# A change to a kernel

A Trainium2 kernel in raw Bass. Each change is traced through the code before it is run; then its result is given, and at the end why.

## The inputs

From the reference program:

~~~python
kernel_name = 'mk_flamingo_gated_d1_seqx_r4_c52ec3'
~~~

The reference program's inputs, by name, type and shape:

~~~text
x: float32 [32, 128, 256]
ctx_1024: float32 [32, 128, 256]
g_xattn: float32 [1]
g_ffn: float32 [1]
L0_xattn_wq_w: float32 [256, 256]
L0_xattn_wq_b: float32 [256]
L0_xattn_wk_w: float32 [256, 256]
L0_xattn_wk_b: float32 [256]
L0_xattn_wv_w: float32 [256, 256]
L0_xattn_wv_b: float32 [256]
L0_xattn_fo_w: float32 [256, 256]
L0_xattn_fo_b: float32 [256]
L0_ffn_weight: float32 [256, 256]
~~~

## The kernel

This version passes the check below. Parts that the changes do not touch are left out, as marked.

~~~python
from contextlib import ExitStack
import concourse.bass as bass
from concourse import mybir
F32 = mybir.dt.float32
F32R = mybir.dt.float32r
ALU = mybir.AluOpType
ACT = mybir.ActivationFunctionType
AX_X = mybir.AxisListType.X
P = 128
HEADS = 16
GROUP = 4
MASKED = -1e30
LN_EPS = 1e-5
TERNARY_EPS = 1e-5
LAG = dict(ln1=0, turn=1, project=5, score=13, value=14, out=20, x1t=21, ffn=22)
CHUNKS = ((0, 1), (2, 3), (4,), (5,))
FIRST = LAG["score"]
AHEAD = 2
C_AHEAD = 2
SLOTS = 26
FREE = 16
SHARED = (*range(14, 27), 28)
ROOMY = 24
TWIN = 27
SLOW = 26
def gated_block(nc, x, ctx, g_xattn, g_ffn, wq, bq, wk, bk, wv, bv, wo, bo, wf, out, q_dram, k_dram, v_dram,
                attn_dram):
    B, L, D = x.shape
    HD = D // HEADS
    KC = D // P
    NT = B
    NG = NT // GROUP
    N = GROUP * L
    SQ = 4
    R = N // 8
    HV = HD + 1
    assert L == P and D == KC * P and HD == 16 and HEADS == 16 and NT % GROUP == 0 and R == 64
    STEPS = NT + LAG["ffn"] + 1
    OPENED = FIRST - LAG["turn"]
    with ExitStack() as es:
        def sb(name, shape, dt=F32):
            return es.enter_context(nc.sbuf_tensor(name, shape, dt))
        def ps(name):
            return es.enter_context(nc.psum_tensor(name, [P, 512], F32))
        def sem(name):
            return es.enter_context(nc.semaphore(name))
        def sems(name, n):
            return [sem(f"{name}{i}") for i in range(n)]
        x_all = sb("x_all", [P, SLOTS, D])
        c_in = sb("c_in", [P, 4, D])
        xn = sb("xn", [P, 4, D])
        xc_t = sb("xc_t", [P, 2, 2, 2 * KC, N], F32R)
        x1_t = sb("x1_t", [P, 2, 2, KC * L], F32R)
        nat = sb("nat", [P, 6, N])
        q_z = sb("q_z", [P, 2, 2, HEADS, R])
        k_z = sb("k_z", [P, 2, GROUP, HEADS, R])
        v_z = sb("v_z", [P, 2, GROUP, HV, R])
        shifted = sb("shifted", [P, 2, 256])
        probs_t = sb("probs_t", [P, 2, 16, 2, HEADS])
        row_max = sb("row_max", [P, 16])
        recip = sb("recip", [P, 16])
        attn = sb("attn", [P, 256])
        attn_t = sb("attn_t", [P, 2, HEADS, R])
        attn_in = sb("attn_in", [P, 2, KC, N])
        stats1 = sb("stats1", [P, 8, 6])
        mv1 = sb("mv1", [P, 8, 2])
        var1 = sb("var1", [P, 8])
        rstd1 = sb("rstd1", [P, 8])
        mr1 = sb("mr1", [P, 8])
        base1 = sb("base1", [P, 8])
        stats2 = sb("stats2", [P, 2, 6])
        mv2 = sb("mv2", [P, 2, 2])
        var2 = sb("var2", [P, 2])
        rstd2 = sb("rstd2", [P, 2])
        gain2 = sb("gain2", [P, 8])
        neg_half = sb("neg_half", [P, 4])
        ident = sb("ident", [P, P])
        in_class = sb("in_class", [P, 8])
        is_low = sb("is_low", [P, 1])
        half_bias = sb("half_bias", [P, 2])
        wq_t = sb("wq_t", [P, 2, KC, D], F32R)
        wk_t = sb("wk_t", [P, 2, KC, D], F32R)
        wv_t = sb("wv_t", [P, 2, KC, D], F32R)
        wo_t = sb("wo_t", [P, KC * D])
        wf_t = sb("wf_t", [P, KC * D], F32R)
        wt = sb("wt", [P, KC * D])
        bo_gated = sb("bo_gated", [P, D])
        bias_col = sb("bias_col", [P, 3 * KC])
        gates = sb("gates", [P, 2])
        gates_t = sb("gates_t", [P, 2])
        scal = sb("scal", [P, 8])
        p_tr = ps("p_tr")
        p_proj = [ps("p_proj0"), ps("p_proj1")]
        p_score = ps("p_score")
        p_tx = ps("p_tx")
        p_value = ps("p_value")
        p_out = ps("p_out")
        p_ffn = ps("p_ffn")
        p_turn = p_tx[:, 0:256]
        p_abs = p_score[:, 256:257]
        w_loaded = sems("w_loaded", 5)
        bias_loaded = [sem("k_bias_loaded"), sem("v_bias_loaded"), sem("q_bias_loaded")]
        gates_loaded = sem("gates_loaded")
        x_loaded = sems("x_loaded", 8)
        c_loaded = sems("c_loaded", 4)
        y_stored = sems("y_stored", 4)
        nat_written = [sem("k_written"), sem("v_written"), sem("q_written")]
        q_stacked = sems("q_stacked", 2)
        k_stacked = sems("k_stacked", 2)
        v_stacked = sems("v_stacked", 2)
        attn_written = sem("attn_written")
        attn_loaded = sems("attn_loaded", 2)
        q_zeroed = sem("q_zeroed")
        k_zeroed = sems("k_zeroed", 2)
        v_zeroed = sems("v_zeroed", 2)
        v_ones = sems("v_ones", 2)
        const_ready = sem("const_ready")
        ones_ready = sem("ones_ready")
        q_bias_scaled = sem("q_bias_scaled")
        is_low_ready = sem("is_low_ready")
        masks_ready = sem("masks_ready")
        warmed = sem("warmed")
        wo_ordered = sem("wo_ordered")
        w_transposed = sem("w_transposed")
        w_hi = sem("w_hi")
        abs_summed = sem("abs_summed")
        abs_total = sem("abs_total")
        setup_chain = sem("setup_chain")
        w_ready = sem("w_ready")
        wf_ready = sem("wf_ready")
        gates_tanh = sem("gates_tanh")
        bo_ready = sem("bo_ready")
        stats1_done = sem("stats1_done")
        mv1_done = sem("mv1_done")
        var1_done = sem("var1_done")
        rstd1_done = sem("rstd1_done")
        mr1_done = sem("mr1_done")
        base1_done = sem("base1_done")
        stats2_done = sem("stats2_done")
        mv2_done = sem("mv2_done")
        var2_done = sem("var2_done")
        rstd2_done = sem("rstd2_done")
        gain2_done = sem("gain2_done")
        mean_ready = sem("mean_ready")
        wt_ready = sem("wt_ready")
        wt_meant = sem("wt_meant")
        xn_ready = sem("xn_ready")
# ... lines 148 to 152 left out
        projected = sem("projected")
        nat_ready = sem("nat_ready")
        scored = sem("scored")
        max_done = sem("max_done")
        shift_done = sem("shift_done")
        probs_turned = sem("probs_turned")
        exp_done = sem("exp_done")
        value_done = sem("value_done")
        recip_done = sem("recip_done")
        attn_kept = sem("attn_kept")
        attn_turned = sem("attn_turned")
        out_done = sem("out_done")
        x1_ready = sem("x1_ready")
        x1_turned = sem("x1_turned")
        x1_hi = sem("x1_hi")
        x1_lo = sem("x1_lo")
        ffn_done = sem("ffn_done")
        y_ready = sem("y_ready")
        y_scaled = sem("y_scaled")
        y_added = sem("y_added")
        weights = [wk, wv, wq, wo, wf]
        w_raw = [attn_t[:, i // 2, 8 * (i % 2):8 * (i % 2) + 8, :].rearrange("p i r -> p (i r)").rearrange(
            "p (c d) -> p c d", c=KC) for i in range(4)]
        w_raw.append(attn_in[:, 0, 0, :].rearrange("p (c d) -> p c d", c=KC))
        wo_raw = attn_in[:, 0, 1, :].rearrange("p (c d) -> p c d", c=KC)
        w_bank = [p_out, p_ffn, p_value, p_out, p_ffn]
        bo_row = attn
        y_part = xn[:, 0:2, :]
        mean_row = attn_in[:, 1, 0, 0:P]
        ones_f = shifted[:, 0, 0:P]
        q_scale = float(HD) ** -0.5
        KINDS = ((wk_t, 1.0, KC, True), (wv_t, 1.0, KC, False), (wq_t, q_scale, 0, True))
        PAIRS = (("c", 0), ("c", 2), ("c", 4), ("x", 0), ("x", 2), ("c", 6), ("x", 4), ("x", 6))
        PLACES = ((0, 0), (0, 1), (0, 2), (0, 3), (0, 4), (0, 5), (1, 0), (1, 1), (1, 2), (1, 3), (1, 4), (1, 5))
        def place(g, c):
            return PLACES.index((g, c)) if g < 2 else 6 * g + c
        def pair_bank(j):
            return (p_tr, p_score, p_tx)[j % 3]
        def tr_bank(t):
            return {8: p_tx, 10: p_value, 11: p_out}.get(t, p_tr)
        def turns(t):
            return 1 + PAIRS.index(("x", t // 2 * 2)) if t < 8 else t + 1
        def c_turns(t):
            return 1 + PAIRS.index(("c", t // 2 * 2)) if t < 8 else t + 1
        def head_minor(w):
            return w.rearrange("p (c i d) -> p c d i", c=KC, i=HEADS)
        def scratch(dram, g):
            if dram is attn_dram:
                return dram[g:g + 1, :, :].rearrange("a p m -> (a p m)")
            n = NT // 2 // NG
            return dram[n * g:n * g + n, :, :, :].rearrange("a m p r -> (a m p r)")
        def chunk_rows(dram, g, c):
            return scratch(dram, g).rearrange("(k c p r) -> c p k r", k=8, c=KC, r=R)[c, :, :, :]
        def class_rows(dram, g, first, n):
            return scratch(dram, g).rearrange("(n f) -> n f", n=P)[first:first + n, :]
        def row(g, u, sq, x, s2):
            return 16 * sq + 8 * x + 4 * s2 + u if g < NG - 1 else 16 * u + 4 * sq + 2 * x + s2
        def x1t_bank(o):
            if o < FREE:
                return p_tx[:, 256:512]
            return p_score[:, 0:256] if o >= TWIN and o % 2 == 1 else p_proj[0][:, 0:256]
        def x1_at(o, part):
            if o < ROOMY:
                return x1_t[:, o % 2, part, :]
            return xc_t[:, 0, 0, o % 4, part * KC * L:(part + 1) * KC * L]
        def ffn_bank(f):
            return (p_proj[1] if f >= FREE and f % 2 == 1 else p_ffn)[:, 0:D]
        def x1t_of(s):
            o = at(s, "x1t")
            if o is None or o == NT - 1:
                return ()
            return (NT - 2, NT - 1) if o == NT - 2 else (o,)
        def biased(s):
            return max(0, min(NT, s - 1, s - 14 if s < 20 else 6 + 2 * (s - 19)))
        def wait_y(engine, f):
            if f in SHARED:
                engine.wait_ge(y_added, SHARED.index(f) + 1)
            else:
                engine.wait_ge(y_ready, f + 1 - sum(1 for n in SHARED if n < f))
        def wait_products(engine, f):
            if f in SHARED:
                engine.wait_ge(y_scaled, SHARED.index(f) + 1)
            else:
                wait_y(engine, f)
        def at(s, stage):
            n = s - LAG[stage]
            if stage in ("x1t", "ffn") and n >= SLOW:
                n = n - 1 if n > SLOW else NT
            return n if 0 <= n < NT else None
        def begun(s, stage):
            return max(0, min(NT, s - LAG[stage] + 1))
        block = es.enter_context(nc.Block())
        @block.sync
        def _(sp):
            def load_x(t):
                if t >= 8:
                    sp.wait_ge(xn_ready, t - 7)
                if t >= SLOTS:
                    sp.wait_ge(y_stored[(t - SLOTS) % 4], 16 * ((t - SLOTS) // 4 + 1))
                sp.dma_start(x_all[:, t % SLOTS, :], x[t, :, :]).then_inc(x_loaded[t % 8], 16)
            def load_c(t):
                if t >= 4:
                    sp.wait_ge(xc_turned, c_turns(t - 4))
                sp.dma_start(c_in[:, t % 4, :], ctx[t, :, :]).then_inc(c_loaded[t % 4], 16)
            def load_weight(i):
                sp.dma_start(w_raw[i], weights[i].rearrange("(c p) d -> p c d", p=P)).then_inc(w_loaded[i], 16)
            def load_bias(i):
                for c in range(KC):
                    b = (bk, bv, bq)[i]
                    if KINDS[i][3]:
                        col = b.rearrange("(i c d a) -> c d i a", c=KC, i=HEADS, a=1)[c, :, :, :]
                    else:
                        col = b[c * P:c * P + P].rearrange("(p a) -> p a", a=1)
                    sp.dma_start(bias_col[:, KC * i + c:KC * i + c + 1], col,
                                 allow_slow_non_contiguous=True).then_inc(bias_loaded[i], 16)
            def load_gates():
                sp.dma_start(bo_row[:, :], bo.rearrange("(a d) -> a d", a=1).to_broadcast([P, D])
                             ).then_inc(gates_loaded, 16)
                for i, g in enumerate((g_xattn, g_ffn)):
                    sp.dma_start(gates[:, i:i + 1],
                                 g.rearrange("(a d) -> a d", a=1).to_broadcast([P, 1])).then_inc(gates_loaded, 16)
            def read_q(g):
                sp.wait_ge(nat_written[2], 32 * (g + 1))
                if g >= 2:
                    sp.wait_ge(scored, GROUP * (g - 1))
                else:
                    sp.wait_ge(q_zeroed, g + 1)
                for a in range(2):
                    sp.dma_start(q_z[64 * a:64 * a + 64, g % 2, a, :, :].rearrange("p i r -> p (i r)"),
                                 class_rows(q_dram, g, 64 * a, 64)).then_inc(q_stacked[g % 2], 16)
            def read_k(g):
                sp.wait_ge(nat_written[0], 32 * (g + 1))
                if g >= 2:
                    sp.wait_ge(scored, GROUP * (g - 1))
                else:
                    sp.wait_ge(k_zeroed[g], 2)
                for b in range(GROUP):
                    for a in range(2):
                        h = 64 * a + 16 * b
                        sp.dma_start(k_z[h:h + 16, g % 2, b, :, :].rearrange("p i r -> p (i r)"),
                                     class_rows(k_dram, g, h, 16)).then_inc(k_stacked[g % 2], 16)
            def read_v(g):
                sp.wait_ge(nat_written[1], 32 * (g + 1))
                if g >= 2:
                    sp.wait_ge(value_done, GROUP * (g - 1))
                else:
                    sp.wait_ge(v_zeroed[g], 2)
                for b in range(GROUP):
                    sp.dma_start(v_z[32 * b:32 * b + 32, g % 2, b, 0:HD, :].rearrange("p d r -> p (d r)"),
                                 class_rows(v_dram, g, 32 * b, 32)).then_inc(v_stacked[g % 2], 16)
            def write_attn(g):
                sp.wait_ge(attn_turned, GROUP * (g + 1))
                sp.dma_start(attn_dram[g, :, :], attn_t[:, g % 2, :, :].rearrange("p i r -> p (i r)")
                             ).then_inc(attn_written, 16)
            def read_attn(g):
                sp.wait_ge(attn_written, 16 * (g + 1))
                if g >= 2:
                    sp.wait_ge(out_done, GROUP * (g - 1))
                for c in range(KC):
                    sp.dma_start(attn_in[:, g % 2, c, :].rearrange("p (k r) -> p k r", r=R),
                                 chunk_rows(attn_dram, g, c)).then_inc(attn_loaded[g % 2], 16)
            def last_rows(u):
                return scratch(attn_dram, NG - 1).rearrange("(u f) -> u f", u=GROUP)[u, :]
            def write_last(u):
                g = NG - 1
                sp.wait_ge(attn_turned, GROUP * g + u + 1)
                sp.dma_start(last_rows(u).rearrange("(p f) -> p f", p=P),
                             attn_t[:, g % 2, 4 * u:4 * u + 4, :].rearrange("p i r -> p (i r)")
                             ).then_inc(attn_written, 16)
            def read_last(u):
                g = NG - 1
                sp.wait_ge(attn_written, 16 * (g + u + 1))
                if u == 0:
                    sp.wait_ge(out_done, GROUP * (g - 1))
                for c in range(KC):
                    sp.dma_start(attn_in[:, g % 2, c, u * P:u * P + P].rearrange("p (k r) -> p k r", k=8),
                                 last_rows(u).rearrange("(k c p r) -> c p k r", k=8, c=KC, p=P)[c, :, :, :]
                                 ).then_inc(attn_loaded[g % 2], 16)
            def store(f):
                wait_y(sp, f)
                sp.dma_start(out[f, :, :], x_all[:, f % SLOTS, :]).then_inc(y_stored[f % 4], 16)
            def step(s):
                a = s - LAG["value"]
                if a >= GROUP and a % GROUP == 0 and a // GROUP < NG:
                    read_attn(a // GROUP - 1)
                if NT - GROUP < a <= NT:
                    read_last(a - 1 - (NT - GROUP))
                if AHEAD <= s + AHEAD < NT:
                    load_x(s + AHEAD)
                if AHEAD <= s + C_AHEAD < NT:
                    load_c(s + C_AHEAD)
                f = at(s - 1, "ffn")
                if f is not None:
                    store(f)
                n = s - LAG["project"]
                if s == FIRST + 1:
                    read_k(1)
                if s == FIRST + 2:
                    read_q(1)
                if s == FIRST + 3:
                    read_v(1)
                if n >= 2 * GROUP and n % GROUP == 3 and n // GROUP < NG:
                    read_k(n // GROUP)
                if n == NT:
                    write_attn(a // GROUP)
                if n >= 3 * GROUP and n % GROUP == 0 and n // GROUP <= NG:
                    read_v(n // GROUP - 1)
                    read_q(n // GROUP - 1)
                if 0 <= a < NT - GROUP and a % GROUP == GROUP - 1 and n != NT:
                    write_attn(a // GROUP)
                elif NT - GROUP <= a < NT:
                    write_last(a - (NT - GROUP))
            load_c(1)
            load_weight(0)
            load_c(3)
            load_x(1)
            load_x(3)
            load_weight(1)
            load_weight(2)
            load_bias(0)
            for t in range(4, 8):
                load_x(t)
            load_c(4)
            load_c(5)
            load_bias(1)
            load_bias(2)
            load_c(6)
            load_c(7)
            load_weight(3)
            load_weight(4)
            load_gates()
            for t in range(8, 13):
                load_x(t)
            read_k(0)
            for t in range(8, 12):
                load_c(t)
            read_q(0)
            load_x(13)
            load_c(12)
            load_c(13)
            read_v(0)
            for t in range(14, FIRST + AHEAD):
                load_x(t)
            load_c(14)
            for s in range(FIRST, STEPS + 1):
                step(s)
            for i in range(4):
                sp.wait_ge(y_stored[i], 16 * (NT // 4))
        @block.gpsimd
        def _(pool):
            pool.memset(ident[:, :], 0.0).then_inc(const_ready, 1)
            pool.memset(neg_half[:, :], -0.5).then_inc(const_ready, 1)
            pool.memset(mean_row[:, :], 1.0 / D).then_inc(mean_ready, 1)
            pool.memset(in_class[:, :], 1.0).then_inc(const_ready, 1)
            pool.wait_ge(const_ready, 3)
            pool.affine_select(out=ident[:, :], in_=ident[:, :], compare_op=ALU.not_equal, fill=1.0, base=0,
                               pattern=[[-1, P]], channel_multiplier=1).then_inc(const_ready, 1)
            pool.affine_select(out=in_class[:, :], in_=in_class[:, :], compare_op=ALU.is_ge, fill=0.0, base=0,
                               pattern=[[-16, 8]], channel_multiplier=1).then_inc(const_ready, 1)
            pool.wait_ge(const_ready, 5)
            pool.affine_select(out=in_class[:, :], in_=in_class[:, :], compare_op=ALU.is_ge, fill=0.0, base=15,
                               pattern=[[16, 8]], channel_multiplier=-1).then_inc(const_ready, 1)
            def fill_q(slot):
                pool.memset(q_z[:, slot, :, :, :], 0.0).then_inc(q_zeroed, 1)
            def fill_k(slot, half):
                pool.memset(k_z[:, slot, 2 * half:2 * half + 2, :, :], 0.0).then_inc(k_zeroed[slot], 1)
            def fill_v(slot, half):
                pool.memset(v_z[:, slot, 2 * half:2 * half + 2, :, :], 0.0).then_inc(v_zeroed[slot], 1)
            def order_wo():
                pool.wait_ge(w_loaded[3], 16)
                nc.gpsimd.tensor_copy(wo_raw.rearrange("p c (d i) -> p c d i", i=HEADS),
                                      w_raw[3].rearrange("p c (i d) -> p c d i", i=HEADS)).then_inc(wo_ordered, 1)
            def spreads1(t, n):
                i = t % 8
                pool.wait_ge(mv1_done, t + n)
                nc.gpsimd.tensor_scalar(var1[:, i:i + n], mv1[:, i:i + n, 1], LN_EPS, None, ALU.add
                                        ).then_inc(var1_done, n)
                pool.wait_ge(var1_done, t + n)
                nc.gpsimd.tensor_tensor(rstd1[:, i:i + n], var1[:, i:i + n], neg_half[:, 0:n], ALU.pow
                                        ).then_inc(rstd1_done, n)
                pool.wait_ge(rstd1_done, t + n)
                if n == 1:
                    nc.gpsimd.tensor_scalar(base1[:, i:i + 1], mv1[:, i, 0:1], rstd1[:, i:i + 1], -1.0, ALU.mult,
                                            ALU.mult).then_inc(base1_done, 1)
                else:
                    nc.gpsimd.tensor_tensor(mr1[:, i:i + n], mv1[:, i:i + n, 0], rstd1[:, i:i + n], ALU.mult
                                            ).then_inc(mr1_done, n)
                    pool.wait_ge(mr1_done, t + n)
                    nc.gpsimd.tensor_scalar(base1[:, i:i + n], mr1[:, i:i + n], -1.0, None, ALU.mult
                                            ).then_inc(base1_done, n)
            def normal1(t):
                i = t % 8
                pool.wait_ge(x_loaded[t % 8], 16 * (t // 8 + 1))
                if t >= 4:
                    pool.wait_ge(xc_turned, turns(t - 4))
                pool.wait_ge(base1_done, t + 1)
                nc.gpsimd.tensor_scalar(xn[:, t % 4, :], x_all[:, t % SLOTS, :], rstd1[:, i:i + 1], base1[:, i:i + 1],
                                        ALU.mult, ALU.add).then_inc(xn_ready, 1)
            def gains2(o):
                i = o % 2
                pool.wait_ge(mv2_done, o + 1)
                nc.gpsimd.tensor_scalar(var2[:, i:i + 1], mv2[:, i, 1:2], LN_EPS, None, ALU.add).then_inc(var2_done, 1)
                pool.wait_ge(var2_done, o + 1)
                nc.gpsimd.tensor_tensor(rstd2[:, i:i + 1], var2[:, i:i + 1], neg_half[:, 0:1], ALU.pow
                                        ).then_inc(rstd2_done, 1)
                if o == 0:
                    pool.wait_ge(setup_chain, 4)
                if o >= 8:
                    wait_y(pool, o - 8)
                pool.wait_ge(rstd2_done, o + 1)
                nc.gpsimd.tensor_tensor(gain2[:, o % 8:o % 8 + 1], rstd2[:, i:i + 1], scal[:, 4:5], ALU.mult
                                        ).then_inc(gain2_done, 1)
            def add_y(f):
                i = SHARED.index(f)
                pool.wait_ge(y_scaled, i + 1)
                nc.gpsimd.tensor_tensor(x_all[:, f % SLOTS, :], x_all[:, f % SLOTS, :], y_part[:, i % 2, :], ALU.add
                                        ).then_inc(y_added, 1)
            def add_bias(o):
                if o == 0:
                    pool.wait_ge(bo_ready, 1)
                pool.wait_ge(xn_ready, o + 1)
                nc.gpsimd.tensor_tensor(x_all[:, o % SLOTS, :], x_all[:, o % SLOTS, :], bo_gated[:, :], ALU.add
                                        ).then_inc(bias_added, 1)
            def step(s):
# ... lines 477 to 501 left out
            spreads1(8, 4)
            for t in range(8, 12):
                normal1(t)
            spreads1(12, 1)
            normal1(12)
            fill_k(1, 0)
            fill_k(1, 1)
            for s in range(FIRST, STEPS):
                step(s)
        @block.scalar
        def _(act):
            def load_c(t):
                act.dma_start(c_in[:, t, :], ctx[t, :, :]).then_inc(c_loaded[t], 16)
            def load_x(t):
                act.dma_start(x_all[:, t, :], x[t, :, :]).then_inc(x_loaded[t], 16)
            def weight_hi(i):
                w, scale, _, minor = KINDS[i]
                act.wait_ge(w_transposed, i + 1)
                src = w_bank[i][:, :]
                to = w[:, 0, :, :].rearrange("p c d -> p (c d)")
                if minor:
                    src = head_minor(src)
                    to = to.rearrange("p (c d i) -> p c d i", c=KC, i=HEADS)
                act.activation(to, src, ACT.Copy, scale=scale).then_inc(w_hi, 1)
            def weights_of():
                act.wait_ge(w_transposed, 4)
                act.activation(wo_t[:, :], w_bank[3][:, :], ACT.Copy).then_inc(w_hi, 1)
                act.wait_ge(w_loaded[4], 16)
                act.activation(wt[:, :],
                               w_raw[4].rearrange("p c d -> p (c d)"), ACT.Abs,
                               accum_out=scal[:, 0:1]).then_inc(abs_summed, 1)
            def gates_of():
                act.wait_ge(gates_loaded, 48)
                act.activation(gates_t[:, :], gates[:, :], ACT.Tanh).then_inc(gates_tanh, 1)
                act.wait_ge(gates_tanh, 1)
                act.activation(bo_gated[:, :], bo_row[:, :], ACT.Copy, scale=gates_t[:, 0:1]).then_inc(bo_ready, 1)
            def write_chunk(g, c):
                act.wait_ge(nat_ready, place(g, c) + 1)
                act.dma_start(chunk_rows((k_dram, v_dram, q_dram)[c // KC], g, c % KC),
                              nat[:, c, :].rearrange("p (k r) -> p k r", r=R)).then_inc(nat_written[c // KC], 16)
            def keep_chunk(g, c):
                i = place(g, c)
                act.wait_ge(projected, i + 1)
                if g == 0:
                    if c // KC < 2:
                        act.wait_ge(bias_loaded[c // KC], 16 * KC)
                    else:
                        act.wait_ge(q_bias_scaled, 1)
                if g > 0:
                    act.wait_ge(nat_written[c // KC], 32 * g)
                src, to = p_proj[i % 2][:, :], nat[:, c, :]
                if g < NG - 1:
                    y = 16 if KINDS[c // KC][3] else 8
                else:
                    y = 4 if KINDS[c // KC][3] else 2
                src = src.rearrange("p (w h y) -> p h w y", h=8, y=y)
                to = to.rearrange("p (h w y) -> p h w y", h=8, y=y)
                act.activation(to, src, ACT.Identity, bias=bias_col[:, c:c + 1]).then_inc(nat_ready, 1)
                write_chunk(g, c)
            def pair_hi(j):
                what, t = PAIRS[j]
                b = 0 if what == "x" else KC
                act.wait_ge(xc_turned, j + 1)
                to = xc_t[:, t // GROUP, 0, b:b + KC, t % GROUP * L:t % GROUP * L + 2 * L]
                act.activation(to.rearrange("p k (t l) -> p k t l", t=2),
                               pair_bank(j)[:, :].rearrange("p (t k l) -> p k t l", t=2, k=KC), ACT.Copy
                               ).then_inc(xc_hi, 1)
            def tile_hi(t):
                g, o = t // GROUP, t % GROUP * L
                act.wait_ge(xc_turned, t + 1)
                if g >= 2:
                    act.wait_ge(projected, 6 * (g - 1))
                act.activation(xc_t[:, g % 2, 0, :, o:o + L], tr_bank(t)[:, :].rearrange("p (b l) -> p b l", b=2 * KC),
                               ACT.Copy).then_inc(xc_hi, 1)
            def scale_y(f):
                i = SHARED.index(f)
                act.wait_ge(ffn_done, f + 1)
                act.wait_ge(gain2_done, f + 1)
                if i >= 2:
                    act.wait_ge(y_added, i - 1)
                act.activation(y_part[:, i % 2, :], ffn_bank(f), ACT.Copy, scale=gain2[:, f % 8:f % 8 + 1]
                               ).then_inc(y_scaled, 1)
            def step(s):
# ... lines 585 to 587 left out
                for o in x1t_of(s):
                    act.wait_ge(x1_turned, o + 1)
                    if ROOMY <= o < ROOMY + 4:
                        act.wait_ge(projected, 6 * NG)
                    elif o >= ROOMY:
                        act.wait_ge(ffn_done, o - 3)
                    elif o >= 2:
                        act.wait_ge(ffn_done, o - 1)
                    act.activation(x1_at(o, 0), x1t_bank(o), ACT.Copy).then_inc(x1_hi, 1)
# ... lines 597 to 650 left out
        def _(dve):
            def fill_v(slot, half):
                dve.memset(v_z[:, slot, 2 * half:2 * half + 2, :, :], 0.0).then_inc(v_zeroed[slot], 1)
            def ones_v(slot):
                dve.wait_ge(v_zeroed[slot], 2)
                for b in range(GROUP):
                    dve.memset(v_z[32 * b:32 * b + 32, slot, b, HD, :], 1.0).then_inc(v_ones[slot], 1)
            def weight_lo(i):
                w, scale, _, minor = KINDS[i]
                dve.wait_ge(w_hi, i + 1)
                for kc in range(KC):
                    src = w_bank[i][:, kc * D:kc * D + D]
                    hi, lo = w[:, 0, kc, :], w[:, 1, kc, :]
                    if minor:
                        src = src.rearrange("p (i d) -> p d i", i=HEADS)
                        hi, lo = (v.rearrange("p (d i) -> p d i", i=HEADS) for v in (hi, lo))
                    dve.scalar_tensor_tensor(out=lo, in0=src, scalar=scale, in1=hi.bitcast(F32),
                                             op0=ALU.mult, op1=ALU.subtract).then_inc(w_ready, 1)
            def scale_q_bias():
                dve.wait_ge(bias_loaded[2], 16 * KC)
                dve.tensor_scalar(bias_col[:, 2 * KC:3 * KC], bias_col[:, 2 * KC:3 * KC], q_scale, None, ALU.mult
                                  ).then_inc(q_bias_scaled, 1)
            def masks():
                dve.wait_ge(const_ready, 6)
                dve.tensor_reduce(is_low[:, :], in_class[:, :].rearrange("p (b s) -> p s b", s=2)[:, 1:2, :], AX_X,
                                  ALU.add).then_inc(is_low_ready, 1)
                dve.wait_ge(is_low_ready, 1)
                dve.tensor_scalar(half_bias[:, 0:1], is_low[:, :], MASKED, None, ALU.mult).then_inc(masks_ready, 1)
                dve.tensor_scalar(half_bias[:, 1:2], is_low[:, :], -1.0, -MASKED, ALU.add, ALU.mult
                                  ).then_inc(masks_ready, 1)
            def mean_abs():
                dve.wait_ge(abs_total, 1)
                dve.tensor_scalar(scal[:, 1:2], p_abs, 1.0 / (D * D), TERNARY_EPS, ALU.mult, ALU.max
                                  ).then_inc(setup_chain, 1)
            def ternary(part):
                above, below = x1_t[:, 0, :, :], x1_t[:, 1, :, :]
                above, below = (v.rearrange("p x d -> p (x d)") for v in (above, below))
                if part == 0:
                    dve.wait_ge(gates_tanh, 1)
                    dve.wait_ge(setup_chain, 1)
                    dve.tensor_scalar(scal[:, 2:3], scal[:, 1:2], 0.5, None, ALU.mult).then_inc(setup_chain, 1)
                    dve.tensor_scalar(scal[:, 3:4], scal[:, 1:2], -0.5, None, ALU.mult).then_inc(setup_chain, 1)
                    dve.tensor_tensor(scal[:, 4:5], scal[:, 1:2], gates_t[:, 1:2], ALU.mult).then_inc(setup_chain, 1)
                elif part == 1:
                    dve.wait_ge(setup_chain, 4)
                    dve.wait_ge(w_transposed, 5)
                    dve.tensor_scalar(above, w_bank[4][:, :], scal[:, 2:3], None, ALU.is_gt).then_inc(setup_chain, 1)
                elif part == 2:
                    dve.tensor_scalar(below, w_bank[4][:, :], scal[:, 3:4], None, ALU.is_lt).then_inc(setup_chain, 1)
                elif part == 3:
                    dve.wait_ge(setup_chain, 6)
                    dve.tensor_tensor(wt[:, :], above.bitcast(F32), below.bitcast(F32), ALU.subtract).then_inc(wt_ready, 1)
                else:
                    dve.wait_ge(wt_meant, 1)
                    dve.tensor_tensor(wf_t[:, :].rearrange("p (c d) -> p c d", c=KC),
                                      wt[:, :].rearrange("p (c d) -> p c d", c=KC),
                                      p_ffn[:, 0:D].rearrange("p (a d) -> p a d", a=1).to_broadcast([P, KC, D]),
                                      ALU.subtract).then_inc(wf_ready, 1)
            def statistics1(t, n):
                for u in range(t, t + n):
                    dve.wait_ge(x_loaded[u % 8], 16 * (u // 8 + 1))
                    if u >= 8:
                        dve.wait_ge(mv1_done, u - 7)
                    dve.bn_stats(stats1[:, u % 8, :], x_all[:, u % SLOTS, :]).then_inc(stats1_done, 1)
                dve.wait_ge(stats1_done, t + n)
                for u in range(t, t + n):
                    if u >= 8:
                        dve.wait_ge(xn_ready, u - 7)
                    dve.bn_aggr(mv1[:, u % 8, :], stats1[:, u % 8, :]).then_inc(mv1_done, 1)
            def pair_lo(j):
                what, t = PAIRS[j]
                b = 0 if what == "x" else KC
                dve.wait_ge(xc_hi, j + 1)
                part = [xc_t[:, t // GROUP, i, b:b + KC, t % GROUP * L:t % GROUP * L + 2 * L].rearrange(
                    "p k (t l) -> p k t l", t=2) for i in range(2)]
                dve.tensor_tensor(part[1], pair_bank(j)[:, :].rearrange("p (t k l) -> p k t l", t=2, k=KC),
                                  part[0].bitcast(F32), ALU.subtract).then_inc(xc_lo, 1)
            def tile_parts(t):
                g, o = t // GROUP, t % GROUP * L
                dve.wait_ge(xc_turned, t + 1)
                dve.wait_ge(projected, place(0, 5) + 1)
                dve.tensor_copy(xc_t[:, g % 2, 0, :, o:o + L], tr_bank(t)[:, :].rearrange("p (b l) -> p b l", b=2 * KC)
                                ).then_inc(opened_hi, 1)
                dve.wait_ge(opened_hi, t - 7)
                low_part(t)
            def tile_lo(t):
                dve.wait_ge(xc_hi, len(PAIRS) + t - OPENED + 1)
                low_part(t)
            def low_part(t):
                g, o = t // GROUP, t % GROUP * L
                dve.tensor_tensor(xc_t[:, g % 2, 1, :, o:o + L], tr_bank(t)[:, :].rearrange("p (b l) -> p b l", b=2 * KC),
                                  xc_t[:, g % 2, 0, :, o:o + L].bitcast(F32), ALU.subtract).then_inc(xc_lo, 1)
            def step(s):
                f = at(s - 1, "ffn")
                if f is not None and f not in SHARED:
                    dve.wait_ge(ffn_done, f + 1)
                    dve.wait_ge(gain2_done, f + 1)
                    dve.scalar_tensor_tensor(out=x_all[:, f % SLOTS, :], in0=ffn_bank(f),
                                             scalar=gain2[:, f % 8:f % 8 + 1],
                                             in1=x_all[:, f % SLOTS, :], op0=ALU.mult, op1=ALU.add).then_inc(y_ready, 1)
                t = at(s, "ln1")
                if t is not None:
# ... lines 753 to 765 left out
                if v is not None:
# ... lines 767 to 771 left out
                    dve.tensor_tensor(attn[:, :].rearrange("p (k d) -> p k d", d=HD), out3[:, :, 0:HD],
                                      recip[:, :].rearrange("p (k a) -> p k a", a=1).to_broadcast([P, 16, HD]),
                                      ALU.mult).then_inc(attn_kept, 1)
                for o in x1t_of(s):
                    dve.wait_ge(x1_hi, o + 1)
                    dve.tensor_tensor(x1_at(o, 1), x1t_bank(o), x1_at(o, 0).bitcast(F32),
                                      ALU.subtract).then_inc(x1_lo, 1)
                if v is not None:
# ... lines 780 to 783 left out
                    if g >= 2:
                        dve.wait_ge(attn_written, 16 * (g - 1))
                    if g < NG - 1:
                        to = attn_t[:, g % 2, :, :].rearrange("p i (b l z u) -> p u z b l i", b=GROUP, l=2, z=2)
# ... lines 788 to 795 left out
                if o is not None:
                    dve.wait_ge(out_done, o + 1)
                    dve.wait_ge(bias_added, o + 1)
                    dve.scalar_tensor_tensor(out=x_all[:, o % SLOTS, :], in0=p_out[:, 0:D], scalar=gates_t[:, 0:1],
                                             in1=x_all[:, o % SLOTS, :], op0=ALU.mult, op1=ALU.add).then_inc(x1_ready, 1)
                    dve.wait_ge(x1_ready, o + 1)
                    if o >= 2:
# ... lines 803 to 839 left out
        def _(pe):
            def turn_weight(i):
                pe.wait_ge(w_loaded[i], 16)
                if i == 3:
                    pe.wait_ge(wo_ordered, 1)
                w = wo_raw if i == 3 else w_raw[i]
                for kc in range(KC):
                    for oc in range(KC):
                        o = kc * D + oc * P
                        last = pe.transpose(w_bank[i][:, o:o + P], w[:, oc, kc * P:kc * P + P], ident[:, :])
                last.then_inc(w_transposed, 1)
            def scores(e):
# ... lines 852 to 869 left out
            def turn_probs(s, e):
                pe.wait_ge(shift_done, e + 1)
                if e >= 1:
                    pe.wait_ge(exp_done, 2 * e)
                else:
                    pe.wait_ge(xc_lo, 9)
                if begun(s, "x1t") > 0:
                    pe.wait_ge(x1_lo, min(begun(s, "x1t"), FREE))
                for s2 in range(2):
                    last = pe.transpose(p_turn[:, P * s2:P * s2 + P], shifted[:, e % 2, P * s2:P * s2 + P], ident[:, :])
                last.then_inc(probs_turned, 1)
            def values(v):
# ... lines 882 to 901 left out
            PARTS = ((0, 0), (0, 1), (1, 0))
            OPENING_PARTS = ((0, 0), (1, 0), (0, 1))
            def warm(n):
                pe.wait_ge(ones_ready, 1)
                for _ in range(n):
                    pe.matmul(p_proj[1][:, 0:P], ones_f[:, :], ones_f[:, :], start=True, stop=True)
            def project(g, c):
# ... lines 909 to 911 left out
                if g >= 2:
                    if c == 0:
                        pe.wait_ge(xc_lo, GROUP * (g + 1))
                elif c % KC == 0:
                    pe.wait_ge(xc_hi, (c_turns if c < 2 * KC else turns)(GROUP * g + 3))
                if i >= 2:
# ... lines 918 to 931 left out
            def turn_pair(j):
# ... lines 933 to 937 left out
                for u in range(t, t + 2):
# ... lines 939 to 944 left out
                    for kc in range(KC):
                        o = (u - t) * KC * L + kc * L
                        last = pe.transpose(pair_bank(j)[:, o:o + L], src[:, kc * P:kc * P + P], ident[:, :])
                last.then_inc(xc_turned, 1)
            def turn_tile(t):
                pe.wait_ge(xn_ready, t + 1)
                pe.wait_ge(c_loaded[t % 4], 16 * (t // 4 + 1))
                if t == 10:
                    pe.wait_ge(w_ready, 3 * KC)
                elif t == 11:
                    pe.wait_ge(w_hi, 4)
                else:
                    pe.wait_ge(xc_lo, {8: 6, 9: 7, OPENED: 10}.get(t, t))
                for i in range(2 * KC):
                    src = xn[:, t % 4, i * P:i * P + P] if i < KC else c_in[:, t % 4, (i - KC) * P:(i - KC) * P + P]
                    last = pe.transpose(tr_bank(t)[:, i * L:(i + 1) * L], src, ident[:, :])
                last.then_inc(xc_turned, 1)
            def mean_weights():
                pe.wait_ge(mean_ready, 1)
                pe.wait_ge(wt_ready, 1)
                for kc in range(KC):
                    last = pe.matmul(p_ffn[:, 0:D], mean_row[:, :], wt[:, kc * D:(kc + 1) * D], start=(kc == 0),
                                     stop=(kc == KC - 1))
                last.then_inc(wt_meant, 1)
            def sum_abs():
                pe.wait_ge(abs_summed, 1)
                pe.wait_ge(ones_ready, 1)
                pe.wait_ge(xc_lo, len(PAIRS))
                pe.matmul(p_abs, ones_f[:, :], scal[:, 0:1], start=True, stop=True).then_inc(abs_total, 1)
            def step(s):
# ... lines 975 to 977 left out
                v = at(s, "value")
                if v is not None:
                    values(v)
                for o in x1t_of(s):
                    pe.wait_ge(x1_ready, o + 1)
                    if o > TWIN:
                        pe.wait_ge(x1_lo, o - 1)
                    elif o == TWIN:
                        pe.wait_ge(shift_done, NT)
                    elif o >= 1:
                        pe.wait_ge(x1_lo, o)
                    if o < FREE:
                        pe.wait_ge(exp_done, 2 * begun(s - 1, "score"))
                    elif o == FREE:
                        pe.wait_ge(nat_ready, 6 * NG - 1)
                    for kc in range(KC):
                        last = pe.transpose(x1t_bank(o)[:, kc * L:(kc + 1) * L], x_all[:, o % SLOTS, kc * P:kc * P + P], ident[:, :])
                    last.then_inc(x1_turned, 1)
                t = at(s, "turn")
                if t is not None:
                    turn_tile(t)
                late = at(s, "x1t") is not None and at(s, "x1t") >= FREE
                if late and e is not None:
                    turn_probs(s, e)
                o = at(s, "out")
                if o is not None:
                    g, q = o // GROUP, o % GROUP
                    if g == NG - 1:
                        pe.wait_ge(attn_loaded[g % 2], 16 * KC * (g // 2 + q + 1))
                    elif q == 0:
                        pe.wait_ge(attn_loaded[g % 2], 16 * KC * (g // 2 + 1))
                    if o >= 1:
                        pe.wait_ge(x1_ready, o)
                    else:
                        pe.wait_ge(wf_ready, 1)
                    for kc in range(KC):
                        last = pe.matmul(p_out[:, 0:D], attn_in[:, g % 2, kc, q * P:q * P + P],
                                         wo_t[:, kc * D:(kc + 1) * D], start=(kc == 0), stop=(kc == KC - 1))
                    last.then_inc(out_done, 1)
                n = at(s, "project")
                chunks = () if n is None else CHUNKS[n % GROUP]
                for c in chunks[:1]:
                    project(n // GROUP, c)
                if not late and e is not None:
                    turn_probs(s, e)
                for c in chunks[1:]:
                    project(n // GROUP, c)
                f = at(s, "ffn")
                if f is not None:
                    pe.wait_ge(x1_lo, f + 1)
                    if f == FREE + 1:
                        pe.wait_ge(nat_ready, 6 * NG)
                    elif f > FREE:
                        wait_products(pe, f - 2)
                    elif f >= 1:
                        wait_products(pe, f - 1)
                    for kc in range(KC):
# ... lines 1035 to 1078 left out
_INS = ["x", "ctx_1024", "g_xattn", "g_ffn", "L0_xattn_wq_w", "L0_xattn_wq_b", "L0_xattn_wk_w", "L0_xattn_wk_b",
        "L0_xattn_wv_w", "L0_xattn_wv_b", "L0_xattn_fo_w", "L0_xattn_fo_b", "L0_ffn_weight"]
def kernel(**inputs):
# ... lines 1082 to 1086 left out
    for name in _INS:
        a = _np.ascontiguousarray(inputs[name])
        arrays[f"in_{name}"] = a
        args.append(nc.dram_tensor(f"in_{name}", a.shape, mybir.dt.from_np(a.dtype), kind="ExternalInput").ap())
    args.append(nc.dram_tensor("out_x", inputs["x"].shape, F32, kind="ExternalOutput").ap())
    batches, tokens, dim = inputs["x"].shape
    for name, shape in (("q", (batches // 2, 4 * dim // P, P, tokens // 2)),
# ... lines 1094 to 1096 left out
        args.append(nc.dram_tensor(f"scratch_{name}", shape, F32, kind="Internal").ap())
# ... lines 1098 to 1101 left out
~~~

## The check

Each version is built for the chip and then run in the instruction-level simulator with its race detector on. The run must end, and the outputs must be finite and agree with the reference within bounds. A version can fail by a data race, a semaphore race, a deadlock, NaN or inf, wrong values, a read of memory that it has not written, or a refusal by the build. The simulator fills memory that was never written with NaN and refuses most reads of bytes that still belong to an earlier tile.

## Change 1, to the kernel above

~~~diff
--- before.py
+++ after.py
@@ -83,7 +83,7 @@
         wv_t = sb("wv_t", [P, 2, KC, D], F32R)
         wo_t = sb("wo_t", [P, KC * D])
         wf_t = sb("wf_t", [P, KC * D], F32R)
-        wt = sb("wt", [P, KC * D])
+        wt = sb("wt", [P, KC * D], F32R)
         bo_gated = sb("bo_gated", [P, D])
         bias_col = sb("bias_col", [P, 3 * KC])
         gates = sb("gates", [P, 2])
@@ -178,7 +178,8 @@
         w_bank = [p_out, p_ffn, p_value, p_out, p_ffn]
         bo_row = attn
         y_part = xn[:, 0:2, :]
-        mean_row = attn_in[:, 1, 0, 0:P]
+        mean_row = x1_t[:, 0, 0, 0:P]
+        wf_abs = attn_in[:, 1, 1, :]
         ones_f = shifted[:, 0, 0:P]
         q_scale = float(HD) ** -0.5
         KINDS = ((wk_t, 1.0, KC, True), (wv_t, 1.0, KC, False), (wq_t, q_scale, 0, True))
@@ -335,8 +336,12 @@
                 a = s - LAG["value"]
                 if a >= GROUP and a % GROUP == 0 and a // GROUP < NG:
                     read_attn(a // GROUP - 1)
+                if a == NT - 1:
+                    write_last(GROUP - 1)
                 if NT - GROUP < a <= NT:
                     read_last(a - 1 - (NT - GROUP))
+                if NT - GROUP < a < NT - 1:
+                    write_last(a - (NT - GROUP))
                 if AHEAD <= s + AHEAD < NT:
                     load_x(s + AHEAD)
                 if AHEAD <= s + C_AHEAD < NT:
@@ -360,8 +365,8 @@
                     read_q(n // GROUP - 1)
                 if 0 <= a < NT - GROUP and a % GROUP == GROUP - 1 and n != NT:
                     write_attn(a // GROUP)
-                elif NT - GROUP <= a < NT:
-                    write_last(a - (NT - GROUP))
+                elif a == NT - GROUP:
+                    write_last(0)
             load_c(1)
             load_weight(0)
             load_c(3)
@@ -383,9 +388,9 @@
             load_gates()
             for t in range(8, 13):
                 load_x(t)
-            read_k(0)
             for t in range(8, 12):
                 load_c(t)
+            read_k(0)
             read_q(0)
             load_x(13)
             load_c(12)
@@ -402,7 +407,6 @@
         def _(pool):
             pool.memset(ident[:, :], 0.0).then_inc(const_ready, 1)
             pool.memset(neg_half[:, :], -0.5).then_inc(const_ready, 1)
-            pool.memset(mean_row[:, :], 1.0 / D).then_inc(mean_ready, 1)
             pool.memset(in_class[:, :], 1.0).then_inc(const_ready, 1)
             pool.wait_ge(const_ready, 3)
             pool.affine_select(out=ident[:, :], in_=ident[:, :], compare_op=ALU.not_equal, fill=1.0, base=0,
@@ -527,7 +531,7 @@
                 act.wait_ge(w_transposed, 4)
                 act.activation(wo_t[:, :], w_bank[3][:, :], ACT.Copy).then_inc(w_hi, 1)
                 act.wait_ge(w_loaded[4], 16)
-                act.activation(wt[:, :],
+                act.activation(wf_abs,
                                w_raw[4].rearrange("p c d -> p (c d)"), ACT.Abs,
                                accum_out=scal[:, 0:1]).then_inc(abs_summed, 1)
             def gates_of():
@@ -700,10 +704,12 @@
                 elif part == 3:
                     dve.wait_ge(setup_chain, 6)
                     dve.tensor_tensor(wt[:, :], above.bitcast(F32), below.bitcast(F32), ALU.subtract).then_inc(wt_ready, 1)
+                    dve.wait_ge(wt_ready, 1)
+                    dve.tensor_scalar(mean_row, ident[:, :], 0.0, 1.0 / D, ALU.mult, ALU.add).then_inc(mean_ready, 1)
                 else:
                     dve.wait_ge(wt_meant, 1)
                     dve.tensor_tensor(wf_t[:, :].rearrange("p (c d) -> p c d", c=KC),
-                                      wt[:, :].rearrange("p (c d) -> p c d", c=KC),
+                                      wt[:, :].bitcast(F32).rearrange("p (c d) -> p c d", c=KC),
                                       p_ffn[:, 0:D].rearrange("p (a d) -> p a d", a=1).to_broadcast([P, KC, D]),
                                       ALU.subtract).then_inc(wf_ready, 1)
             def statistics1(t, n):
~~~

### Trace

1. Hunks in order.
 - `wt` becomes F32R.
 - `mean_row` moves from `attn_in[:, 1, 0, 0:P]` to `x1_t[:, 0, 0, 0:P]`; new `wf_abs` names `attn_in[:, 1, 1, :]`.
 - SP `step`: `write_last(3)` goes before `read_last(2)` at `a == NT - 1`; `write_last(1)` and `write_last(2)` go directly after their step's `read_last`; `write_last(0)` stays at the end.
 - SP prologue: `read_k(0)` goes after `load_c(8..11)`.
 - Pool: the `mean_row` memset with its `mean_ready` increment is removed.
 - ScalarE: the Abs output goes to `wf_abs`.
 - VectorE: `ternary(3)` gains a wait on `wt_ready` and a `tensor_scalar` that writes `mean_row`; `ternary(4)` reads `wt` bitcast to F32.

2. Sizes. `assert HD == 16 and HEADS == 16` gives D = 256 and KC = 2; L = 128 and N = 512. `wt` stays 512 4-byte elements, so space does not grow. `wf_abs` is [P, 512], equal to the flattened `w_raw[4]`. `mean_row` is [P, 128] inside a 256-element row of `x1_t`.

3. Does any `const_ready` count lose an increment? The removed memset raised `mean_ready` only. The `ident`, `neg_half` and `in_class` memsets still give 3; two selects give 5, the last 6. The new `mean_ready` increment is one, and `mean_weights` waits for 1. The counts hold.

4. Who writes `mean_row` before the PE reads it? The new `tensor_scalar(mean_row, ident, 0.0, 1.0 / D, mult, add)` gives 1/256 everywhere, provided `ident` is finite and finished. VectorE has waited for `w_transposed` ≥ 5 in part 1, after PE transposes that take `ident` as an operand. The PE's own first wait on `const_ready` is in left-out lines. `masks()` also waits for `const_ready` 6 on VectorE, though its call is left out too. removed

5. Does the new write destroy live data? `above` covers `x1_t[:, 0, :, :]`, so `mean_row` overlaps its first 128 columns. The subtraction reads `above` and raises `wt_ready`; `dve.wait_ge(wt_ready, 1)` stands before the new write. The Trainium skill warns that VectorE's DRAIN after every op does not itself make a same-engine read-after-write safe; here this semaphore wait orders the write after the read.

6. Can `x1_hi` of tile 0 overwrite `mean_row` while the PE still reads it? ScalarE for o = 0 waits for `x1_turned` 1. That needs `x1_ready` 1, which needs `out_done` 1, before which the PE waits for `wf_ready` 1. Part 4 raises that after `wt_meant`, the completion of the mean matmuls. The order closes through `pe.wait_ge(wf_ready, 1)`.

7. Are the matmul operands legal and exact? Both are F32R now: `mean_row` from `x1_t`, and `wt`. Both are produced directly by VectorE in F32R tensors, as `above` and `below` already are. Values 1/256 and -1, 0, 1 need almost no mantissa, so a reduced-precision multiply loses nothing. The output is 256 fp32 columns in one bank, with `start` on kc = 0. VectorE's reads of `p_ffn` in parts 1 and 2 finished by `setup_chain` 6, before `wt_ready`. Part 4 reads `wt` and `p_ffn` as F32 after `wt_meant`. No shape differs.

8. Does `wf_abs` collide? `w_raw[4]` and `wo_raw` are in slot 0, chunks 0 and 1. Slot 1, chunk 1 is first loaded by `read_attn(1)`, after `attn_written` 32. That follows group 1's VectorE work, after setup passed `abs_total`, which follows `abs_summed`. Nothing printed reads `wf_abs`; the accumulator in `scal[:, 0:1]` still feeds `sum_abs`. ScalarE no longer writes `wt`, whose only writer is part 3.

9. Can the moved `read_k(0)` hang SP? `load_c(8)` and `load_c(9)` wait for `xc_turned` 3, `load_c(10)` and `load_c(11)` for 6. Pair 5 is `("c", 6)`, whose tiles were queued earlier. Its bank is `p_tx`, freed by the parts of pair 2. Key stacking is needed by scores; the loads need only the pair turns. The call still precedes `read_q(0)`, which already stood behind these loads. The body of `scores` is left out. No cycle appears.

10. SP tail by hand. The schedule (x1t o = 16 at step 37 awaiting the end of projection) fits NT = 32, NG = 8. At a = 28, `read_attn(6)` waits for 112, and later `write_last(0)` runs. At a = 29, `read_last(0)` waits for 128, then `write_last(1)` waits for `attn_turned` 30. At a = 30, `read_last(1)` waits for 144, then `write_last(2)` waits for 31. At a = 31, `write_last(3)` waits for 32, then `read_last(2)` waits for 160. At a = 32, `read_last(3)` waits for 176. All writes precede their reads.

11. Do the earlier writes hold up what they need? `attn_turned` 32 belongs to value 31 in step 45; the PE's output tile there is 25, in group 6, already loaded by `read_attn(6)`. A later `store` affects only `y_stored`, whose printed waits are `load_x(26..31)`, finished by step 29, and the end. No cycle.

12. Can `read_last(2)` pass its wait of 160 on increments of `write_last(3)`? Both writes may be in flight on `attn_written`, and SP has awaited only 144. The Trainium skill says completion is not FIFO per issuing engine and that two DMAs sharing a semaphore can fill an intermediate count. On the chip this is thus a hazard, and nothing printed makes `write_last(3)` wait for write 2 to land.

13. How near is it on this schedule? `write_last(2)` is issued after `attn_turned` 31, and `write_last(3)` only after 32, a whole value step later; its 16 increments must beat those of the earlier write. The unchanged PE wait on `attn_loaded[1]` for q = 0 is 16·2·4 = 128, while `read_last(1..3)` can already add increments without awaiting `read_last(0)`. A checker that treated increments from one queue as unordered would object there too, so the same-queue order appears to be accepted. That lowers the hazard without removing it.

14. Weighing. The `mean_row` and `wf_abs` moves are closed by `wt_ready`, `wf_ready` and the setup chain, with exact values. No hang or build refusal follows from the printed lines. The riskiest new access is the `read_last(2)` read of the scratch rows, guarded by `sp.wait_ge(attn_written, 16 * (g + u + 1))` with two writes possibly outstanding. If the checker separates them, a semaphore race comes first. The likelier forecast is a pass.

Verdict before the run: it passes the check (chance of passing: 66 in 100).

### Result

The version failed with a semaphore race.

~~~text
SemaphoreRace: SP (I-444) waits for semaphore $134 attn_written >= 160, which can be met by SP (I-438) (incremented it to 160) and also by SP (I-442) (incremented it to 176): on hardware the wait may pass after either.
~~~

## Trying a fix

Step 12 found this fault. I-444 is the wait for 160 in `read_last(2)`, I-438 is `write_last(2)`, which brings `attn_written` to 160, and I-442 is `write_last(3)`, which brings it to 176. A wait for 160 before `write_last(3)` orders the increments and keeps the early write.

~~~diff
--- before.py
+++ after.py
@@ -338,4 +338,5 @@
                     read_attn(a // GROUP - 1)
                 if a == NT - 1:
+                    sp.wait_ge(attn_written, 16 * (NG + GROUP - 2))
                     write_last(GROUP - 1)
                 if NT - GROUP < a <= NT:
~~~

With NG = 8 and GROUP = 4 the new wait asks for 160, and only the writes already issued can supply it. `write_last(3)` then starts after they landed, so its increment to 176 follows every increment that `read_last(2)` counts. No cycle arises, since `write_last(2)` was issued one step earlier. The other tail writes already follow such a wait. The remaining risk is a hidden fault in the moved `mean_row`, `wf_abs` or `attn_loaded` uses. Chance of passing: 87 in 100.

The patched version failed with a semaphore race.

~~~text
SemaphoreRace: PE (I-5046) waits for semaphore $136 attn_loaded1 >= 192, which can be met by SP (I-445) (incremented it to 176), SP (I-446) (incremented it to 192) and also by SP (I-450) (incremented it to 208), SP (I-451) (incremented it to 224): on hardware the wait may pass after either.
~~~

### A second try, on top of the first

The run shows the first fault gone and a hidden one behind it. The PE wait in `out` for q = 2 asks `attn_loaded[1]` for 16·2·(3 + 2 + 1) = 192. I-445 and I-446, the two chunks of `read_last(2)`, bring it to 176 and 192; I-450 and I-451, those of `read_last(3)`, bring it to 208 and 224. Before the change `write_last(3)` stood between these reads, and its full increment, awaited by `read_last(3)`, likely ordered `read_last(2)` as well. The change put that write first, so nothing orders the two reads. `read_last(0)` and `read_last(1)` still have an awaited write behind them. The repair makes SP wait for 16·2·(3 + 3) = 192 before `read_last(3)`, which keeps the early write.

~~~diff
--- before.py
+++ after.py
@@ -326,4 +326,6 @@
                 if u == 0:
                     sp.wait_ge(out_done, GROUP * (g - 1))
+                if u == GROUP - 1:
+                    sp.wait_ge(attn_loaded[g % 2], 16 * KC * (g // 2 + u))
                 for c in range(KC):
                     sp.dma_start(attn_in[:, g % 2, c, u * P:u * P + P].rearrange("p (k r) -> p k r", k=8),
~~~

Groups 1, 3 and 5 supply 96 and `read_last(0..2)` another 96, all issued before the new wait, so it is met exactly at 192 and cannot hang. `read_last(3)` is then ordered after every increment that the PE wait for 192 counts. The PE waits for 128 and 160 keep their order through the writes between the reads. A third fault elsewhere in the change stays possible, but the reported wait is already late in the run. Chance of passing: 90 in 100.

The patched version passed the check.

The run confirms that the two added waits clear both reported races; the patched version was not run on a chip. The patch cures both faults: 160 holds back `write_last(3)`, and 192 holds back `read_last(3)`. It keeps the early write but gives up the overlap of writes 2 and 3 and of reads 2 and 3. The moves of `mean_row` and `wf_abs` ran only together with the rest.

## Why change 1 failed

The rule that decides the first fault is in the message and in the Trainium skill's DMA page: partial counts of two DMAs in flight on one semaphore can mix. Before the change `write_last(3)` was issued only after `read_last(2)` had awaited 160.

The second fault has the same rule on `attn_loaded[1]`. An increment that a wait did not count is safe when ordered after the wait or after the counted increments. Before the change each of the first three tail reads had a later write behind it, and the next read awaited that write's full count. These DMAs span 128 partitions and use all 16 engines, where an increment lands only after every earlier write of its engine. Moving `write_last(3)` took this from `read_last(2)`.

On the chip the result could be wrong: a wait met by part of a later DMA's increments lets a reader use scratch rows or `attn_in` columns that have not landed. Whether the timing ever allows it there is not run.

The trace in hindsight. Step 12 found the first fault. Step 13 then went wrong: "the same-queue order appears to be accepted". It rested on an inference about the `attn_loaded` wait of 128 for q = 0. `attn_loaded[1]` has 96 from three earlier groups and 32 from `read_last(0)`. Step 13 missed that `read_last(1)` first awaits the full count of `write_last(1)`, which SP issues after `read_last(0)`. That wait was therefore no clear example of two DMAs in flight on one count.

The same look at the reads would have shown the second fault: after the change no awaited write lies between `read_last(2)` and `read_last(3)`, so the PE wait of 192 is exposed. Step 10 listed that order and checked only that writes precede their reads.

Step 13 was also wrong that write 3's "16 increments must beat those of the earlier write": any sixteen of the 32 outstanding increments meet the wait of 160. Counting 144 awaited plus two outstanding 16s was enough before the run. Step 14's "The likelier forecast is a pass" went against step 12's own finding.

To carry over. When a change moves a DMA ahead of a wait on the semaphore it raises, count the increments that may be outstanding: if the later DMA shares the semaphore with the one awaited, issue order on one queue does not make the wait safe. Then check which other DMAs the moved one had kept in order from its old place.
